# A change to a kernel

A Trainium2 kernel in Tile for eight cores. Each change is traced through the code before it is run; then its result is given, and at the end why.

## The inputs

From the reference program:

~~~python
kernel_name = 'mk_conv_preact_d2_conv_nchw64_dcf710'
~~~

The reference program's inputs, by name, type and shape, before any split over the cores:

~~~text
x: bfloat16 [32, 64, 128, 128]
L0_conv_weights1: bfloat16 [64, 64, 20, 20]
~~~

## The kernel

This version passes the check below.

~~~python
import ml_dtypes
import numpy as np
from contextlib import ExitStack
from concourse import mybir
from concourse.libnrt import PhysicalAddress, logical_to_physical_core_id
from concourse.kernels.custom_comms.operand import get_peer_info
ACT = mybir.ActivationFunctionType
ALU = mybir.AluOpType
BF = mybir.dt.bfloat16
F32 = mybir.dt.float32
N2 = 128 * 128
NM = 20
KM = 21
YGAIN = 1.0
def input_shard_spec():
    return {
        "x": (("core_a", "core_b", "hbm"), None, None, None),
        "L0_conv_weights1": (None, None, ("core_a", "core_b"), None),
    }
def _consts():
    th = 2 * np.pi / 128
    k = np.arange(KM)
    rp = np.arange(64)
    j = np.arange(128)
    cols, off = [], {}
    def put(name, a):
        a = np.asarray(a, np.float64).reshape(a.shape[0], -1)
        full = np.zeros((128, a.shape[1]))
        full[: a.shape[0]] = a
        off[name] = (sum(c.shape[1] for c in cols), a.shape[1])
        cols.append(full)
    def blk(m):
        z = np.zeros((128, 128))
        z[:64, :64] = m
        z[64:, 64:] = m
        return z
    f1 = np.zeros((2, 64, 2, 2, 2, KM))
    for h in range(2):
        for par in range(2):
            a = th * np.outer(2 * rp + par, k)
            f1[h, :, par, h, 0] = np.cos(a)
            f1[h, :, par, h, 1] = np.sin(a)
    put("F1", f1.reshape(128, -1))
    def perm(f):
        p = np.zeros((64, 64))
        p[f(rp) % 64, rp] = 1
        return blk(p)
    A, B, C = perm(lambda r: 64 - r), perm(lambda r: 63 - r), perm(lambda r: 62 - r)
    put("P0_0", A)
    put("P0_1", B)
    put("P1_0", -B)
    put("P1_1", -C)
    n_early = sum(c.shape[1] for c in cols)
    c2, s2 = np.cos(th * np.outer(j, k)), np.sin(th * np.outer(j, k))
    gg = np.zeros((128, KM, 2, 3, NM))
    phi = th * (np.arange(KM)[:, None] + np.arange(NM)[None, :])
    w1, w2 = 1 - np.sin(phi), np.cos(phi)
    cl, sl, ch, sh = c2[:, None, :NM], s2[:, None, :NM], c2[:, None, 1:], s2[:, None, 1:]
    gg[:, :, 0, 0], gg[:, :, 0, 1], gg[:, :, 0, 2] = -sh, w1 * cl - w2 * sl, cl
    gg[:, :, 1, 0], gg[:, :, 1, 1], gg[:, :, 1, 2] = -ch, -w1 * sl - w2 * cl, -sl
    put("GG", gg)
    I = np.eye(64)
    up = np.eye(64, k=1)
    dn = np.eye(64, k=-1)
    put("X2I", blk(2 * I))
    put("Se", blk(I + up))
    put("So", blk(I + dn))
    put("D_0", blk(up - I))
    put("D_1", blk(I - dn))
    put("D2_0", blk(2 * (up - I)))
    put("D2_1", blk(2 * (I - dn)))
    e0, e1 = np.zeros((64, 64)), np.zeros((64, 64))
    e0[0, 0] = 4
    e1[63, 63] = -4
    put("E_0", blk(e0))
    put("E_1", blk(e1))
    put("I64", I)
    hh = np.zeros((128, 128))
    hh[0:20], hh[32:52] = c2.T[:20], -s2.T[1:]
    hh[64:84], hh[96:116] = s2.T[:20], c2.T[1:]
    put("H", hh)
    b = np.zeros((2, 2, KM, 2, 2, 64))
    for h in range(2):
        for par in range(2):
            a = th * np.outer(k, 2 * rp + par)
            b[h, 0, :, par, h] = np.cos(a)
            b[h, 1, :, par, h] = -np.sin(a)
    put("B", b.reshape(4 * KM, -1))
    bfc, o1 = np.concatenate(cols, 1), dict(off)
    cols.clear()
    off.clear()
    hs = np.zeros((128, 2))
    hs[:64, 0] = 1
    hs[64:, 1] = 1
    put("hsel", hs)
    put("hselH", hs / 2)
    G = np.kron(np.eye(32), np.ones((2, 2)))
    put("G1", G)
    put("G2", (G - 4 * np.eye(64)) / (4 * N2))
    put("G3", 2 * np.eye(64) - G)
    put("G4", G / (2 * N2))
    ht = np.zeros((64, 128))
    ht[:32, :64] = 1
    ht[32:, 64:] = 1
    put("hselT", ht)
    put("Dm", np.concatenate([np.eye(32), np.eye(32)], 0))
    return bfc.astype(np.float32), o1, n_early, np.concatenate(cols, 1).astype(np.float32), dict(off)
def kernel(tc, ins, outs):
    nc = tc.nc
    x, wsh, out = ins["x"], ins["L0_conv_weights1"], outs[0]
    bfc, bo, ne, fc, fo = _consts()
    NB, CC, R = 4, 4, 2
    NT = 32 // CC
    T = NB * NT
    chunks = [(0, 1), (1, 1)] + [(t, 2) for t in range(2, T - 2, 2)] + [(T - 2, 1), (T - 1, 1)]
    NCH = len(chunks)
    RG = [list(range(8))]
    EN = mybir.EngineType
    with ExitStack() as es:
        P1 = lambda name, bufs: es.enter_context(tc.sbuf_pool(name=name, bufs=bufs))
        cp = P1("const", 1)
        xpool = P1("xin", 4)
        rp_ = P1("ring", 1)
        wk = P1("work", 2)
        sm = P1("small", 2)
        s1 = P1("single", 1)
        jp = P1("junk", 2)
        x3 = P1("xpp", 3)
        psA = es.enter_context(tc.psum_pool(name="psA", bufs=2))
        psY = es.enter_context(tc.psum_pool(name="psY", bufs=2))
        psG = es.enter_context(tc.psum_pool(name="psG", bufs=2))
        V, S_, T_, G_ = nc.vector, nc.scalar, nc.tensor, nc.gpsimd
        cb = cp.tile([128, bfc.shape[1]], BF, name="cb")
        cf = cp.tile([128, fc.shape[1]], F32, name="cf")
        bt = nc.inline_tensor(bfc.astype(ml_dtypes.bfloat16), name="bfconst")
        ft = nc.inline_tensor(fc, name="f32const")
        def K(name, p=128, a=0, n=None):
            o, w = bo[name]
            n = w - a if n is None else n
            return cb[0:p, o + a:o + a + n]
        def KF(name, p=128, a=0, n=None):
            o, w = fo[name]
            n = w - a if n is None else n
            return cf[0:p, o + a:o + a + n]
        X = [None] * NB
        def load(b, eng, parts=2):
            if X[b] is None:
                X[b] = xpool.tile([128, 32, 2, 128], BF, name="xt")
            n = 32 // parts
            for q in range(parts):
                for h in range(2):
                    eng.dma_start(
                        out=X[b][64 * h:64 * h + 64, n * q:n * q + n].rearrange("p c r w -> p c (r w)"),
                        in_=x[b, 32 * h + n * q:32 * h + n * q + n].rearrange("c (p r) w -> p c (r w)", r=2))
        es.enter_context(tc.manual_schedule(engines={EN.PE, EN.Activation, EN.DVE, EN.Pool, EN.SP}))
        S_.dma_start(cb[:, 0:ne], bt[:, 0:ne])
        load(0, nc.sync)
        nc.sync.dma_start(cb[:, ne:], bt[:, ne:])
        nc.sync.dma_start(cf[:], ft[:])
        wraw = xpool.tile([128, 32, 2, 128], BF, name="xt")
        wv = wraw[0:64].rearrange("p c r w -> p (c r w)")[:, 0:6400].rearrange("i (o k) -> i k o", k=100)
        nc.sync.dma_start(out=wv.rearrange("i k o -> i o k"), in_=wsh[:, :, :, :].rearrange("i o a k -> i o (a k)"))
        load(1, nc.sync)
        wr = cp.tile([64, 100, 64], BF, name="wr")
        eps8 = cp.tile([128, 1], F32, name="eps8")
        tiny = cp.tile([64, 1], F32, name="tiny")
        V.memset(eps8[:], 1e-8)
        V.memset(tiny[:], 1e-30)
        XR = cp.tile([64, 22, 32], BF, name="XR")
        V.memset(XR[:], 0.0)
        Mi = XR[:, 20:0:-1, 0:20]
        LL = [cp.tile([128, 32, 2, 2, KM], BF, name=f"L_{i}") for i in range(2)]
        for t in LL:
            V.memset(t[:], 0.0)
        ring = rp_.tile([128, 7, R, 2 * CC * 256], BF, name="ring")
        snd1 = [cp.tile([64, 8, 100], BF, name=f"snd1_{b}") for b in range(2)] * 2
        rcv1 = [cp.tile([64, 8, 100], BF, name=f"rcv1_{b}") for b in range(2)] * 2
        snd2 = [cp.tile([64, 8, 105], BF, name=f"snd2_{b}") for b in range(2)] * 2
        rcv2 = [cp.tile([64, 8, 105], BF, name=f"rcv2_{b}") for b in range(2)] * 2
        shared = [ring[:]] + [t[:] for t in rcv1[:2] + rcv2[:2]]
        cc = es.enter_context(tc.collective(replica_groups=RG, shared_outs=shared, sems=8 * R + 2 * NB))
        recv = [[cc.sems[p * R + s] for s in range(R)] for p in range(7)]
        cred = [cc.sems[7 * R + s] for s in range(R)]
        a2a = cc.sems[8 * R:]
        G_.tensor_copy(wr[:, 0:70], wv[:, 0:70])
        state, fw = {}, {}
        def start_fwd(b):
            if b not in fw:
                fw[b] = (s1.tile([128, 2 * KM, 64], BF, name="Ts"), sm.tile([128, 3, 32], F32, name="acc"))
            return fw[b]
        def sq_act(b, g):
            acc = start_fwd(b)[1]
            for c in (4 * g, 4 * g + 1):
                jk = jp.tile([128, 256], BF, name="ja")
                S_.activation(jk[:], X[b][:, c].rearrange("p r w -> p (r w)"), ACT.Square, accum_out=acc[:, 0, c:c + 1])
        def sq_dve(b, g):
            acc = start_fwd(b)[1]
            for c in (4 * g + 2, 4 * g + 3):
                xc = X[b][:, c].rearrange("p r w -> p (r w)")
                jk = jp.tile([128, 256], BF, name="jb")
                V.scalar_tensor_tensor(jk[:], in0=xc, scalar=1.0, in1=xc, op0=ALU.mult, op1=ALU.mult,
                                       accum_out=acc[:, 0, c:c + 1])
        def tp(b, g):
            xt, Ts, c0 = X[b], start_fwd(b)[0], 4 * g
            pt = psA.tile([128, 4, 84], F32, name="pa")
            for i in range(4):
                for par in range(2):
                    T_.matmul(pt[:, i, :], lhsT=xt[:, c0 + i, par, :], rhs=K("F1", a=84 * par, n=84),
                              start=par == 0, stop=par == 1)
            S_.copy(Ts[:].rearrange("p m (h c) -> p c h m", h=2)[:, c0:c0 + 4],
                    pt[:].rearrange("p c (h m) -> p c h m", h=2))
        def cr(b, g):
            xt, acc, c0 = X[b], start_fwd(b)[1], 4 * g
            pz = psY.tile([128, 4, 2, 64], F32, name="py")
            first = True
            for par in range(2):
                T_.matmul(pz[:, :, par, 1:64], lhsT=K(f"P0_{par}"), rhs=xt[:, c0:c0 + 4, par, 127:64:-1],
                          start=first, stop=False, skip_group_check=True)
                first = False
            for par in range(2):
                T_.matmul(pz[:, :, par, 0:63], lhsT=K(f"P1_{par}"), rhs=xt[:, c0:c0 + 4, par, 126:63:-1],
                          start=False, stop=par == 1, skip_group_check=True)
            for i in range(4):
                jk = jp.tile([128, 2, 64], BF, name="jc")
                V.scalar_tensor_tensor(jk[:], in0=pz[:, i], scalar=1.0, in1=xt[:, c0 + i, :, 0:64],
                                       op0=ALU.mult, op1=ALU.mult, accum_out=acc[:, 1, c0 + i:c0 + i + 1])
        def piece(b, g):
            sq_act(b, g)
            sq_dve(b, g)
            tp(b, g)
            cr(b, g)
        def fin1(b):
            xt = X[b]
            Ts, acc = fw[b]
            psp = psY.tile([128, 2, 2, 2, 32], F32, name="py")
            first = True
            for kind, mat in ((0, "P0"), (1, "P1")):
                for par in range(2):
                    for i in range(2):
                        T_.matmul(psp[:, kind, i, par, :], lhsT=K(f"{mat}_{par}"), rhs=xt[:, :, par, (0, 63)[kind] + 64 * i],
                                  start=first, stop=(kind, par, i) == (1, 1, 1), skip_group_check=True)
                        first = False
            sp = s1.tile([128, 32, 2, 2, 2], F32, name="sp")
            for kind in range(2):
                V.tensor_tensor(sp[:, :, kind], psp[:, kind].rearrange("p i r c -> p c r i"),
                                xt[:, :, :, 63 * kind:63 * kind + 65:64], ALU.mult)
            V.tensor_reduce(acc[:, 2, :], sp[:].rearrange("p c k r i -> p c (k r i)"), op=ALU.add, axis=mybir.AxisListType.X)
            Rw = sm.tile([64, KM, KM], F32, name="Rw")
            D = sm.tile([64, NM, NM], BF, name="D")
            pab = [psA.tile([64, 512], F32, name="pa") for _ in range(2)]
            for k1 in range(KM):
                bk, j = (0, k1) if k1 < 12 else (1, k1 - 12)
                for cs in range(2):
                    lt = Ts[:, KM * cs + k1, :]
                    a0 = (2 * k1 + cs) * 60
                    lo, hi = 0, 60
                    if k1 == 12:
                        T_.matmul(pab[0][:, 480:500], lhsT=lt, rhs=K("GG", a=a0, n=20), start=False, stop=cs == 1,
                                  skip_group_check=True)
                        lo = 20
                    if k1 == 20:
                        hi = 20
                    T_.matmul(pab[bk][:, 40 * j + lo:40 * j + hi], lhsT=lt, rhs=K("GG", a=a0 + lo, n=hi - lo),
                              start=k1 in (0, 12) and cs == 0, stop=k1 == 20 and cs == 1, skip_group_check=True)
            vr = [p[:, 20:500].rearrange("o (a t k) -> o a t k", t=2, k=NM) for p in pab]
            S_.copy(Rw[:, 0:12, 0:20], vr[0][:, :, 0])
            S_.copy(Rw[:, 12:20, 0:20], vr[1][:, 0:8, 0])
            S_.copy(Rw[:, 20, 0:20], Rw[:, 0, 0:20])
            S_.copy(Rw[:, :, 20:21], Rw[:, :, 0:1])
            S_.copy(D[:, 0:12], vr[0][:, :, 1])
            S_.copy(D[:, 12:20], vr[1][:, 0:8, 1])
            state[b] = (Rw, D, None)
        def fin2(b):
            Ts, acc = fw[b]
            Rw, D, _ = state[b]
            pst = psA.tile([64, 8], F32, name="pa")
            for q in range(3):
                T_.matmul(pst[:, q:q + 1], lhsT=KF(f"G{q + 1}", p=64), rhs=Rw[:, 0, 0:1], start=True, stop=True,
                          skip_group_check=True)
            for q, (rr, col, nm) in enumerate(((0, 3, "hsel"), (1, 3, "hsel"), (2, 3, "hselH"), (0, 4, "hsel"))):
                for h in range(2):
                    T_.matmul(pst[32 * h:32 * h + 32, col:col + 1], lhsT=acc[:, rr, :], rhs=KF(nm, a=h, n=1),
                              start=q == 0 or q == 3, stop=q >= 2, skip_group_check=True)
            st = sm.tile([64, 8], F32, name="st")
            EO = s1.tile([64, 4, 2, 100], BF, name="EO")
            def eo_(eo):
                V.tensor_tensor(
                    EO[:, :, eo].rearrange("i a (q k) -> i a q k", k=20),
                    Rw[:, 0:20, 0:20].rearrange("i (a q) k -> i a q k", a=4),
                    Rw[:, 20:0:-1, 20:0:-1].rearrange("i (a q) k -> i a q k", a=4),
                    ALU.add if eo == 0 else ALU.subtract)
            eo_(0)
            V.tensor_copy(st[:, 0:5], pst[:, 0:5])
            V.scalar_tensor_tensor(st[:, 5:6], in0=st[:, 0:1], scalar=st[:, 1:2], in1=st[:, 3:4], op0=ALU.mult, op1=ALU.add)
            V.tensor_scalar(st[:, 6:7], st[:, 5:6], 1e-30, None, ALU.max)
            S_.activation(st[:, 6:7], st[:, 6:7], ACT.Sqrt, scale=float(N2))
            eo_(1)
            V.tensor_copy(EO[:, 0, 0, 0:1], st[:, 2:3])
            V.reciprocal(st[:, 7:8], st[:, 6:7])
            V.tensor_scalar(snd1[b][:].rearrange("i r f -> i (r f)"), EO[:].rearrange("i a h f -> i (a h f)"), st[:, 7:8], None, ALU.mult)
            n1 = cc.remote_dma_broadcast_einops(rcv1[b][:], snd1[b][:], remote_sem=a2a[2 * b], rearrange="R P S F -> S P R F")
            cc.wait_inc(a2a[2 * b], n1, acquire=[rcv1[b][:]])
            state[b] = (Rw, D, st)
        def mix(b, qs):
            s4 = snd2[b][:].rearrange("o r (q k) -> o k q r", k=21)
            for q in qs:
                pm = psA.tile([64, 20, 8], F32, name="pa")
                for i in range(20):
                    T_.matmul(pm[:, i, :], lhsT=wr[:, 20 * q + i, :], rhs=rcv1[b][:, :, 20 * q + i], start=True, stop=True)
                (S_.copy if q % 2 else V.tensor_copy)(s4[:, 0:20, q, :], pm[:])
            if 4 in qs:
                V.tensor_copy(s4[:, 20], s4[:, 0])
                n2 = cc.remote_dma_broadcast_einops(rcv2[b][:], snd2[b][:], remote_sem=a2a[2 * b + 1], rearrange="R P S F -> S P R F")
                cc.wait_inc(a2a[2 * b + 1], n2, acquire=[rcv2[b][:]])
        def modes1(b):
            Rw, D, st = state[b]
            r2 = rcv2[b][:].rearrange("o (a h) (q k) -> o h a q k", h=2, k=21)
            U4, V4 = r2[:, 0], r2[:, 1]
            M4 = Mi.rearrange("o (a q) k -> o a q k", a=4)
            V.tensor_tensor(M4[:, :, 1:5], U4[:, :, 1:5, 0:20], V4[:, ::-1, 4:0:-1, 20:0:-1], ALU.subtract)
            V.tensor_tensor(M4[:, 1:4, 0], U4[:, 1:4, 0, 0:20], V4[:, 3:0:-1, 0, 20:0:-1], ALU.subtract)
            V.tensor_tensor(M4[:, 0, 0], U4[:, 0, 0, 0:20], V4[:, 0, 0, 20:0:-1], ALU.subtract)
            s2 = sm.tile([64, 16], F32, name="s2")
            jm = s1.tile([64, 20, 20], BF, name="jm")
            V.scalar_tensor_tensor(jm[:], in0=Mi, scalar=1.0, in1=Mi, op0=ALU.mult, op1=ALU.mult, accum_out=s2[:, 0:1])
            V.tensor_scalar(s2[:, 1:2], XR[:, 20, 0:1], 0.5 ** 0.5, None, ALU.mult)
            V.scalar_tensor_tensor(s2[:, 2:3], in0=s2[:, 1:2], scalar=s2[:, 1:2], in1=s2[:, 0:1], op0=ALU.mult, op1=ALU.add)
            S_.activation(s2[:, 3:4], s2[:, 2:3], ACT.Sqrt, scale=float(N2) ** 3 / YGAIN ** 2, bias=tiny[:, 0:1])
            jd = s1.tile([64, 20, 20], BF, name="jd")
            V.scalar_tensor_tensor(jd[:], in0=Mi, scalar=2.0, in1=D[:], op0=ALU.mult, op1=ALU.mult, accum_out=s2[:, 5:6])
            V.reciprocal(s2[:, 4:5], s2[:, 3:4])
            Is = sm.tile([64, 64], BF, name="Is")
            V.tensor_scalar(Is[:], K("I64", p=64), s2[:, 4:5], None, ALU.mult)
            state[b] = (Rw, D, st, s2, Is)
        def modes2(b):
            Is = state[b][4]
            L = LL[b % 2]
            XF = XR[:].rearrange("o r k -> o (r k)")
            for g in range(3):
                pl = psA.tile([64, 7, 64], F32, name="pa")
                for i in range(7):
                    o = 32 * (20 - 7 * g - i)
                    T_.matmul(pl[:, i, :], lhsT=XF[:, o:o + 64], rhs=Is[:], start=True, stop=True)
                src_ = pl[:].rearrange("p u (h c) -> p u h c", h=2)
                for uv in range(2):
                    dst_ = L[64 * uv:64 * uv + 64, :, :, uv, 7 * g:7 * g + 7].rearrange("p c h u -> p u h c")
                    (S_.copy if uv == 0 else V.tensor_copy)(dst_, src_)
        def stats1(b):
            Rw, D, st, s2, Is = state[b]
            V.tensor_scalar(s2[:, 6:7], s2[:, 4:5], float(N2), None, ALU.mult)
            V.tensor_tensor(s2[:, 8:9], s2[:, 2:3], s2[:, 4:5], ALU.mult)
            V.scalar_tensor_tensor(s2[:, 7:8], in0=s2[:, 5:6], scalar=s2[:, 4:5], in1=st[:, 4:5], op0=ALU.mult, op1=ALU.add)
            V.scalar_tensor_tensor(s2[:, 10:11], in0=XR[:, 20, 0:1], scalar=s2[:, 6:7], in1=Rw[:, 0, 0:1], op0=ALU.mult, op1=ALU.add)
            V.scalar_tensor_tensor(s2[:, 11:12], in0=s2[:, 8:9], scalar=s2[:, 6:7], in1=s2[:, 7:8], op0=ALU.mult, op1=ALU.add)
            pg = psA.tile([64, 2], F32, name="pa")
            T_.matmul(pg[:], lhsT=KF("G4", p=64), rhs=s2[:, 10:12], start=True, stop=True)
            V.tensor_copy(s2[:, 12:14], pg[:])
            D2 = sm.tile([64, 2, 32], F32, name="D2")
            V.tensor_tensor(s2[:, 14:15], s2[:, 12:13], s2[:, 12:13], ALU.mult)
            V.tensor_scalar(D2[:, 0], KF("Dm", p=64), s2[:, 12:13], None, ALU.mult)
            V.tensor_tensor(s2[:, 14:15], s2[:, 13:14], s2[:, 14:15], ALU.subtract)
            V.tensor_scalar(s2[:, 14:15], s2[:, 14:15], 0.0, 1e-5, ALU.max, ALU.add)
            V.reciprocal(s2[:, 15:16], s2[:, 14:15])
            V.tensor_scalar(D2[:, 1], KF("Dm", p=64), s2[:, 15:16], None, ALU.mult)
            state[b] = D2
        def stats2(b):
            D2 = state[b]
            pb = psA.tile([128, 2, 32], F32, name="pa")
            T_.matmul(pb[:], lhsT=KF("hselT", p=64), rhs=D2[:], start=True, stop=True)
            mub = sm.tile([128, 32], BF, name="mub")
            r2b = sm.tile([128, 32], F32, name="r2b")
            V.tensor_copy(mub[:], pb[:, 0])
            V.tensor_copy(r2b[:], pb[:, 1])
            state[b] = (mub, r2b)
        tiles = {}
        def A_(t):
            b, c0 = t // NT, t % NT * CC
            L = LL[b % 2]
            pu = psA.tile([84, 4, 128], F32, name="pa")
            for i in range(4):
                T_.matmul(pu[:, i, :], lhsT=L[:, c0 + i].rearrange("p h v u -> p (h v u)"), rhs=K("H"), start=True, stop=True)
            U = wk.tile([84, 4, 128], BF, name="U")
            S_.copy(U[:], pu[:])
            tiles[t] = U
        def B_(t):
            b, c0 = t // NT, t % NT * CC
            U = tiles[t]
            xp = x3.tile([128, 4, 2, 132], BF, name="xp")
            for par in range(2):
                py = psY.tile([128, 4, 128], F32, name="py")
                T_.matmul(py[:], lhsT=K("B", p=84, a=128 * par, n=128), rhs=U[:], start=True, stop=True)
                V.tensor_tensor(xp[:, :, par, 1:129], py[:], X[b][:, c0:c0 + 4, par, :], ALU.add)
            if t == 0:
                stats2(0)
            mub, r2b = state[b]
            V.tensor_copy(xp[:, :, :, 0:130:129], mub[:, c0:c0 + 4].unsqueeze(2).unsqueeze(3).to_broadcast([128, 4, 2, 2]))
            d = wk.tile([128, 4, 2, 128], BF, name="d")
            V.tensor_tensor(d[:], xp[:, :, :, 2:130], xp[:, :, :, 0:128], ALU.subtract)
            tiles[t] = [xp, d, None, [None, None]]
        def G1_(t, par):
            b, c0 = t // NT, t % NT * CC
            mub, r2b = state[b]
            xp, d, s, pgs = tiles[t]
            pg = psG.tile([128, 2, 512], F32, name="pg")
            sm_, do_ = (("X2I", "Se"), ("So", "X2I"))[par]
            o = 1 - par
            T_.matmul(pg[:, 1], lhsT=K(f"D2_{par}"), rhs=xp[:, :, o, 1:129], start=True, stop=False)
            T_.matmul(pg[:, 1], lhsT=K(f"D_{par}"), rhs=xp[:, :, o, 0:128], start=False, stop=False)
            T_.matmul(pg[:, 1], lhsT=K(f"D_{par}"), rhs=xp[:, :, o, 2:130], start=False, stop=False)
            T_.matmul(pg[:, 1], lhsT=K(f"E_{par}"), rhs=mub[:, c0:c0 + 4].unsqueeze(2).to_broadcast([128, 4, 128]),
                      start=False, stop=True)
            T_.matmul(pg[:, 0], lhsT=K(sm_), rhs=d[:, :, 0, :], start=True, stop=False)
            T_.matmul(pg[:, 0], lhsT=K(do_), rhs=d[:, :, 1, :], start=False, stop=True)
            pgs[par] = pg
        def Sq(t, par):
            if par == 0:
                tiles[t][2] = wk.tile([128, 4, 2, 128], BF, name="s")
            xp, d, s, pgs = tiles[t]
            sq = wk.tile([128, 2, 512], BF, name="sq")
            S_.activation(sq[:], pgs[par][:], ACT.Square)
            V.tensor_tensor(s[:, :, par, :], sq[:, 0].rearrange("p (c w) -> p c w", c=4),
                            sq[:, 1].rearrange("p (c w) -> p c w", c=4), ALU.add)
        def tail(t):
            b, c0 = t // NT, t % NT * CC
            mub, r2b = state[b]
            xp, d, s, _ = tiles.pop(t)
            for g in range(2):
                sv = s[:, 2 * g:2 * g + 2].rearrange("p c r w -> p (c r w)")
                S_.activation(sv, sv, ACT.Sqrt, scale=r2b[:, c0 + 2 * g:c0 + 2 * g + 1], bias=eps8[:, 0:1])
            V.tensor_tensor(X[b][:, c0:c0 + 4], s[:], xp[:, :, :, 1:129], ALU.add)
            for i, (t0, n) in enumerate(chunks):
                if t0 + n - 1 == t:
                    exchange(i, t0, n)
        def exchange(i, t0, n):
            b, c0, nc_ = t0 // NT, t0 % NT * CC, n * CC
            s = i % R
            ot = X[b][:, c0:c0 + nc_].rearrange("p c r w -> p c (r w)")
            def dst(p, h):
                return out[4 * p + b, 32 * h + c0:32 * h + c0 + nc_].rearrange("c (p r) w -> p c (r w)", r=2)
            for arm in tc.SwitchCoreId([EN.Pool, EN.SP], n=128):
                rank = arm.logical % 8
                base = arm.logical - rank
                def phys(r):
                    return PhysicalAddress.from_phys(logical_to_physical_core_id(base + r, arm.node_id_4), node_id=arm.node_id_4)
                if rank == 0:
                    for h in range(2):
                        nc.sync.dma_start(out=dst(0, h), in_=ot[64 * h:64 * h + 64])
                    for p in range(7):
                        sl = ring[:, p, s, 0:nc_ * 256]
                        n_in = get_peer_info(phys(p + 1), arm.pa).peer_dma_mask.bit_count()
                        cc.wait_inc(recv[p][s], n_in, acquire=[sl])
                        for h in range(2):
                            nc.sync.dma_start(out=dst(p + 1, h), in_=sl[64 * h:64 * h + 64].rearrange("p (c w) -> p c w", c=nc_))
                    u = i - 1
                    if u >= 0 and u + R < NCH:
                        for p in range(7):
                            info = get_peer_info(arm.pa, phys(p + 1))
                            cc.remote_sem_update(cred[u % R], pid=info.peer_pid, routing_id=info.peer_routing_id,
                                                 dma_engine_mask=1 << (info.peer_dma_mask.bit_length() - 1),
                                                 release=[ring[:, p, u % R]])
                else:
                    info = get_peer_info(arm.pa, phys(0))
                    if i >= R:
                        cc.wait_inc(cred[s], 1, block_collective=True)
                    cc.remote_dma(ring[:, rank - 1, s, 0:nc_ * 256], ot.rearrange("p c w -> p (c w)"),
                                  remote_sem=recv[rank - 1][s], pid=info.peer_pid,
                                  routing_id=info.peer_routing_id, dma_engine_mask=info.peer_dma_mask)
        for g in range(8):
            piece(0, g)
        fin1(0)
        fin2(0)
        for g in range(2):
            piece(1, g)
        S_.copy(wr[:, 70:100], wv[:, 70:100])
        mix(0, (0, 1, 2, 3, 4))
        load(2, S_)
        for g in range(2, 8):
            sq_act(1, g)
            if g < 5:
                sq_dve(1, g)
        for g in range(2, 4):
            tp(1, g)
            cr(1, g)
        load(3, S_)
        modes1(0)
        modes2(0)
        for g in range(4, 6):
            tp(1, g)
        A_(0)
        stats1(0)
        B_(0)
        A_(1)
        def pieces(b, *gs):
            for g in gs:
                piece(b, g)
        def late(b, *gs):
            for g in gs:
                if g >= 5:
                    sq_dve(b, g)
                if g >= 6:
                    tp(b, g)
                cr(b, g)
        work = {
            (0, 0): [lambda: late(1, 4, 5)],
            (0, 1): [lambda: late(1, 6, 7), lambda: fin1(1)],
            (0, 2): [lambda: fin2(1)],
            (0, 3): [lambda: pieces(2, 0, 1)],
            (0, 4): [lambda: mix(1, (0, 1, 2))],
            (0, 5): [lambda: mix(1, (3, 4)), lambda: pieces(2, 2)],
            (0, 6): [lambda: pieces(2, 3, 4), lambda: modes1(1)],
            (1, 0): [lambda: pieces(2, 5, 6)],
            (1, 1): [lambda: pieces(2, 7), lambda: fin1(2)],
            (1, 2): [lambda: fin2(2)],
            (1, 3): [lambda: pieces(3, 0, 1)],
            (1, 4): [lambda: mix(2, (0, 1, 2))],
            (1, 5): [lambda: mix(2, (3, 4)), lambda: pieces(3, 2)],
            (1, 6): [lambda: pieces(3, 3, 4), lambda: modes1(2)],
            (2, 0): [lambda: pieces(3, 5, 6)],
            (2, 1): [lambda: pieces(3, 7), lambda: fin1(3)],
            (2, 2): [lambda: fin2(3)],
            (2, 4): [lambda: mix(3, (0, 1, 2))],
            (2, 5): [lambda: mix(3, (3, 4))],
            (2, 6): [lambda: modes1(3)],
        }
        for t in range(T):
            b, q = divmod(t, NT)
            if q == NT - 1 and b + 1 < NB:
                modes2(b + 1)
                stats1(b + 1)
                A_(t + 1)
                stats2(b + 1)
            if t > 0:
                Sq(t - 1, 1)
            if t + 1 < T:
                B_(t + 1)
            if t > 1 or t == 0:
                pass
            for f in work.get((b, q), []):
                if t > 0:
                    f()
            if t > 0:
                tail(t - 1)
            G1_(t, 0)
            Sq(t, 0)
            if t + 2 < T and (t + 2) % NT:
                A_(t + 2)
            G1_(t, 1)
            if t == 0:
                for f in work[(0, 0)]:
                    f()
        Sq(T - 1, 1)
        tail(T - 1)
~~~

## The check

Each version is built for the chip and then run in the instruction-level simulator with its race detector on. The run must end, and the outputs must be finite and agree with the reference within bounds. A version can fail by a data race, a semaphore race, a deadlock, NaN or inf, wrong values, a read of memory that it has not written, or a refusal by the build. The simulator fills memory that was never written with NaN and refuses most reads of bytes that still belong to an earlier tile. Tile gives a tile its slot at its first write; tiles of one tag take their slots in the order in which the code first writes them, while other ready work may be reordered; a deadlock over slots is found when the kernel is built.

## Change 1, to the kernel above

~~~diff
--- before.py
+++ after.py
@@ -418,6 +418,10 @@
             xp, d, s, pgs = tiles[t]
             sq = wk.tile([128, 2, 512], BF, name="sq")
             S_.activation(sq[:], pgs[par][:], ACT.Square)
+            pgs[par] = sq
+        def Ad(t, par):
+            xp, d, s, pgs = tiles[t]
+            sq = pgs[par]
             V.tensor_tensor(s[:, :, par, :], sq[:, 0].rearrange("p (c w) -> p c w", c=4),
                             sq[:, 1].rearrange("p (c w) -> p c w", c=4), ALU.add)
         def tail(t):
@@ -427,7 +431,7 @@
             for g in range(2):
                 sv = s[:, 2 * g:2 * g + 2].rearrange("p c r w -> p (c r w)")
                 S_.activation(sv, sv, ACT.Sqrt, scale=r2b[:, c0 + 2 * g:c0 + 2 * g + 1], bias=eps8[:, 0:1])
-            V.tensor_tensor(X[b][:, c0:c0 + 4], s[:], xp[:, :, :, 1:129], ALU.add)
+            G_.tensor_tensor(X[b][:, c0:c0 + 4], s[:], xp[:, :, :, 1:129], ALU.add)
             for i, (t0, n) in enumerate(chunks):
                 if t0 + n - 1 == t:
                     exchange(i, t0, n)
@@ -490,63 +494,61 @@
         stats1(0)
         B_(0)
         A_(1)
-        def pieces(b, *gs):
-            for g in gs:
-                piece(b, g)
         def late(b, *gs):
-            for g in gs:
-                if g >= 5:
-                    sq_dve(b, g)
-                if g >= 6:
-                    tp(b, g)
-                cr(b, g)
-        work = {
-            (0, 0): [lambda: late(1, 4, 5)],
-            (0, 1): [lambda: late(1, 6, 7), lambda: fin1(1)],
-            (0, 2): [lambda: fin2(1)],
-            (0, 3): [lambda: pieces(2, 0, 1)],
-            (0, 4): [lambda: mix(1, (0, 1, 2))],
-            (0, 5): [lambda: mix(1, (3, 4)), lambda: pieces(2, 2)],
-            (0, 6): [lambda: pieces(2, 3, 4), lambda: modes1(1)],
-            (1, 0): [lambda: pieces(2, 5, 6)],
-            (1, 1): [lambda: pieces(2, 7), lambda: fin1(2)],
-            (1, 2): [lambda: fin2(2)],
-            (1, 3): [lambda: pieces(3, 0, 1)],
-            (1, 4): [lambda: mix(2, (0, 1, 2))],
-            (1, 5): [lambda: mix(2, (3, 4)), lambda: pieces(3, 2)],
-            (1, 6): [lambda: pieces(3, 3, 4), lambda: modes1(2)],
-            (2, 0): [lambda: pieces(3, 5, 6)],
-            (2, 1): [lambda: pieces(3, 7), lambda: fin1(3)],
-            (2, 2): [lambda: fin2(3)],
-            (2, 4): [lambda: mix(3, (0, 1, 2))],
-            (2, 5): [lambda: mix(3, (3, 4))],
-            (2, 6): [lambda: modes1(3)],
-        }
+            return [lambda g=g: ((tp(b, g) if g >= 6 else None), cr(b, g)) for g in gs]
+        def pcs(b, *gs):
+            return [lambda g=g: (tp(b, g), cr(b, g)) for g in gs]
+        pre, work = {}, {}
+        work[0, 0] = late(1, 4, 5)
+        pre[0, 0] = [lambda: sq_dve(1, 5)]
+        work[0, 1] = late(1, 6, 7) + [lambda: fin1(1)]
+        pre[0, 1] = [lambda: sq_dve(1, 6), lambda: sq_dve(1, 7)]
+        for b in range(3):
+            if b:
+                work[b, 1] = work.get((b, 1), []) + [lambda b=b: fin1(b + 1)]
+            work[b, 2] = [lambda b=b: fin2(b + 1)]
+            work[b, 4] = [lambda b=b: mix(b + 1, (0, 1, 2))]
+            work[b, 5] = [lambda b=b: mix(b + 1, (3, 4))]
+            work[b, 6] = [lambda b=b: modes1(b + 1)]
+            work[b, 7] = [lambda b=b: stats1(b + 1)]
+            if b < 2:
+                for (p, c), gs in (((b, 3), (0, 1)), ((b, 5), (2,)), ((b, 6), (3,)), ((b, 7), (4,)),
+                                   ((b + 1, 0), (5, 6)), ((b + 1, 1), (7,))):
+                    work[p, c] = pcs(b + 2, *gs) + work.get((p, c), [])
+                    pre[p, c] = [lambda b=b, g=g: (sq_dve(b + 2, g), sq_act(b + 2, g)) for g in gs] + pre.get((p, c), [])
+        def run(tab, key):
+            for f in tab.get(key, []):
+                f()
         for t in range(T):
             b, q = divmod(t, NT)
-            if q == NT - 1 and b + 1 < NB:
+            last = q == NT - 1
+            if last and b + 1 < NB:
                 modes2(b + 1)
-                stats1(b + 1)
-                A_(t + 1)
-                stats2(b + 1)
+            run(pre, (b, q))
             if t > 0:
                 Sq(t - 1, 1)
-            if t + 1 < T:
+                Ad(t - 1, 1)
+            if t + 1 < T and not last:
                 B_(t + 1)
-            if t > 1 or t == 0:
-                pass
-            for f in work.get((b, q), []):
-                if t > 0:
-                    f()
+            if q == 0 and t > 0:
+                run(work, (b, q))
             if t > 0:
                 tail(t - 1)
             G1_(t, 0)
             Sq(t, 0)
+            if q != 0:
+                run(work, (b, q))
+            if last and t + 1 < T:
+                A_(t + 1)
             if t + 2 < T and (t + 2) % NT:
                 A_(t + 2)
+            Ad(t, 0)
             G1_(t, 1)
             if t == 0:
-                for f in work[(0, 0)]:
-                    f()
+                run(work, (b, q))
+            if last and t + 1 < T:
+                stats2(b + 1)
+                B_(t + 1)
         Sq(T - 1, 1)
+        Ad(T - 1, 1)
         tail(T - 1)
~~~

### Trace

1. The diff, hunk by hunk.
- `Sq` is split. The ACT square into `sq` stays, and `pgs[par] = sq` replaces the PSUM tile in the list. The DVE add into `s` moves to the new `Ad`.
- In `tail`, the add into `X[b]` moves from `V` to `G_`.
- The `work` table is rebuilt. `sq_dve`/`sq_act` move to a new `pre` table, `tp`/`cr` stay in `work`, and `stats1` gets key (b,7).
- The main loop is reordered. `work` runs after `Sq(t, 0)` for q != 0. On the last tile of a block, `A_(t+1)` follows the work, and `stats2` and `B_(t+1)` come at the end. The tags affected in order include sq, s, xp, d, U, pa, py, pg, mub and r2b.

2. `Sq`/`Ad`: does every `Ad` find `sq` and `s`? `G1_(t,0)` sets `pgs[0]=pg`, `Sq(t,0)` creates `s` and replaces the entry with `sq`, and `Ad(t,0)` reads it. `G1_(t,1)` sets `pgs[1]=pg`, and the next trip runs `Sq(t,1)` then `Ad(t,1)`. The end has `Sq(T - 1, 1)`, `Ad(T - 1, 1)`, `tail(T - 1)`. `tail(t-1)` pops the entry after both halves of `s` are written. Names and bytes match.

3. Slots of sq (2) and s (2). At trip t the order is sq(t-1,1), its `Ad`, sq(t,0), the work, its `Ad`. Sq(t,0) takes the slot of sq(t-1,0), which `Ad(t-1,0)` read one trip earlier. No work item uses tag sq. s(t) is first written in `Ad(t,0)`, and the slot of s(t-2) was freed by the Pool add of `tail(t-2)`, one trip before. The DVE now waits on Pool there, but on an earlier Pool instruction.

4. pg (2 tiles of two banks): `G1_(t,0)` needs pg(t-1,0), read by `Sq(t-1,0)`. `G1_(t,1)` needs pg(t-1,1), read by `Sq(t-1,1)` at the head of trip t. Both readers precede. The eight banks (2 + 2 + 4) are as before.

5. U (2), xp (3), d (2) at a block edge, t=7. Trip 6 makes no U, since (6+2)%8 is 0. U(7) was read by `B_(7)` in trip 6. Trip 7 runs `A_(8)`, then `A_(9)` because 9%8=1, so U(8) and U(9) fill two slots before `B_(8)` reads U(8). Neither needs a later release: U(6) and U(7) are already read. Trip 8 runs `B_(9)` and then `A_(10)`, which takes U(8)'s slot. xp: `B_(8)` at the end of trip 7 coexists with xp(7), and xp(6) was last read by `tail(6)` in trip 7. In a middle trip, `B_(t+1)` holds xp(t-1), xp(t), xp(t+1), exactly three, with xp(t-2) freed by `tail(t-2)`. d(t+1) takes d(t-1), last read by `G1_(t-1,1)`. No slot cycle arises.

6. pa and py: could a work item hold them across another? `tp`, `cr`, `mix`, `modes2`, `stats1`, `stats2`, `A_` and `B_` each evacuate their tile before returning. `fin1` takes two pa tiles and reads both out in its own body. Since each list item is called whole, no overlap beyond two exists.

7. The tables by hand.
- (0,0): `cr(1,4)`, `cr(1,5)`, with pre `sq_dve(1,5)`. The prologue already did `tp` 4 and 5 and `sq_dve` up to 4.
- (0,1): pre `sq_dve` 6 and 7; work tp/cr 6, 7, then `fin1(1)`.
- Block 2: (0,3) 0,1; (0,5) 2; (0,6) 3; (0,7) 4; (1,0) 5,6; (1,1) 7. At b=1, `work.get((b, 1), []) + [fin1(2)]` appends after group 7.
- Block 3 repeats this: (1,3) to (2,1), ending in `fin1(3)`.

All eight groups are covered, so every `acc` column is written before `fin2`. The `b=b, g=g` defaults and the arguments of `pcs`/`late` bind the right values.

8. Ts has one slot. Does Ts(2) get written while Ts(1) is needed? `pre` at (0,3) writes `acc` but not Ts; the first write of Ts(2) is `tp(2,0)` in the work of (0,3). `fin1(1)` at (0,1) was the last reader of Ts(1), since `fin2` only unpacks it. This closes, also for block 3.

9. `state` through a block edge. At (0,6) `modes1(1)` stores five items. Trip 7 starts with `modes2(1)`, which reads item 4. Its work list is `pcs(2,4)` then `stats1(1)`, which stores D2. After `G1_(7,1)`, `stats2(1)` stores (mub, r2b), then `B_(8)` reads it. XR is next overwritten by `modes1(2)` at (1,6). `tail(7)` in trip 8 uses `state[0]`. mub(2) at t=15 reuses mub(0), whose readers ended earlier (r2b(0)'s last is `tail(7)`). Nothing is read under a missing name.

10. The Pool add: operands `s`, `xp` and `X[b]` are all bf16 in SBUF, partition plus at most three free dims, so GpSimd's lack of a PSUM port is not hit. The odd start `1:129` is 2 bytes off a word, and the Trainium skill's SBUF page requires only element alignment. GpSimd does elementwise work slower, with fp32 arithmetic, so the bf16 result stays within rounding.

11. Is the Pool write ordered before its readers? In `exchange`, rank 0 reads `ot` by `nc.sync.dma_start`, a tracked cross-engine access. Other ranks read it in `cc.remote_dma`. The Trainium skill's GPSIMD page warns that the eight cores are not held by program order and that a wait on the completion semaphore is needed. Here the access is a tracked `X[b]` region passed as the source, so the dependency is derived from that access rather than taken from the queue. How the library attaches that wait inside a switch arm is not printed; the printed lines show no bypass of tracking.

12. Can the add on Pool close a deadlock with the credits? Assume Pool is the engine that stops. A sender at exchange i waits `cred[s]`, sent by rank 0 at exchange i-1 (u = i-2). Exchange 2 needs the credit of u=0, sent at rank 0's exchange 1. Rank 0's exchange i-1 needs the senders' chunk i-1, already sent before they stop. The add for a later tail sits behind the wait, but rank 0's earlier adds do not need it. The broadcasts of `fin2` and `mix` are at the same code point on all cores, and their waits need only earlier sends. All waits point backward. The last guard, `u + R < NCH`, leaves the counts as they were.

13. Receive-buffer reuse: `fin2(2)` at (1,2) refills rcv1[0], read by `mix(0)` before snd2(0) went out. `mix(2)` at (1,5) refills rcv2[0], read by `modes1(0)` ahead of `fin2(1)` on the DVE queue. The relative order fin2, mix, modes1 is unchanged, and no semaphore of `cc` gains an increment.

14. Weighing: no slot, name, coverage or credit fault was found. The riskiest new access is the Pool write of `X[b][:, c0:c0 + 4]` read by `cc.remote_dma` on the same chunk. It is closed by the tracked operand `ot`, and the pass forecast carries the residual doubt of that wait's unseen form.

Verdict before the run: it passes the check (chance of passing: 80 in 100).

### Result

The version passed the check.

## Why change 1 passed

A near version read memory that it had not written, or went out of bounds:

~~~text
concourse.bass_interp.WorkerFailure: Worker process crashed during simulation: 1 (exit code 1), 2 (exit code 1), 3 (exit code 1), 4 (exit code 1), 5 (exit code 1), 6 (exit code 1), 7 (exit code 1), 8 (exit code 1)
Worker 1 raised RuntimeError: Attempt to read data for sbuf tensor Ts_2258 (id: 198) accessed memory that's potentially conflicting with
- Ts_512 (line 189, id: 97)
(The other workers' errors are in this exception's `raised`, and on stderr.)
~~~

From that version to this one:

~~~diff
--- before.py
+++ after.py
@@ -506,5 +506,5 @@
         for b in range(3):
             if b:
-                work[b, 1] = [lambda b=b: fin1(b + 1)]
+                work[b, 1] = work.get((b, 1), []) + [lambda b=b: fin1(b + 1)]
             work[b, 2] = [lambda b=b: fin2(b + 1)]
             work[b, 4] = [lambda b=b: mix(b + 1, (0, 1, 2))]
~~~

The easiest place to break was the rebuilt `work` table, where two writers share the keys (1,1) and (2,1). In the loop, b=0 stores `pcs(2, 7)` under (1,1) and b=1 stores `pcs(3, 7)` under (2,1). The next pass then reaches the `fin1` line for that same key. `work[b, 1] = work.get((b, 1), []) + [lambda b=b: fin1(b + 1)]` keeps the stored group 7 and puts `fin1` after it. So `tp` and `cr` of all eight groups run before `fin1`.

The near version assigned `[lambda b=b: fin1(b + 1)]` alone, so group 7 of blocks 2 and 3 vanished: channels 28 to 31 of `Ts` and of `acc[:, 1]` went unwritten. `fin1` multiplies by whole rows `Ts[:, KM * cs + k1, :]`. Pool `single` has one buffer, so the missing channels still held an earlier block's bytes. The message reports a read of `Ts_2258` in conflict with `Ts_512`. `Ts_2258` is likely block 2's tile, since its `fin1` comes first.

The rule that a read of an earlier tile's bytes is refused comes from the stated check and the message; the lost list entry comes from the code. `pre` never lost its group 7, and (0,1) was guarded by `if b:`.

The trace in hindsight. The forecast was right. Step 7 decided it: "At b=1, `work.get((b, 1), []) + [fin1(2)]` appends after group 7", so all eight groups are written. Step 8 adds the single `Ts` slot, where a missing group would show.

Step 3 is false in "At trip t the order is sq(t-1,1), its `Ad`, sq(t,0), the work, its `Ad`": at t=8 and 16 the work runs before `tail(t-1)` and `Sq(t,0)`, and at t=0 it runs after `G1_(0,1)`; from t=24 on there is no work. Its slot conclusion stands, because no work item uses tag sq.

Step 11 rested on library code not printed. The result shows that the simulator accepted the Pool add feeding `cc.remote_dma`; the chip was not run.

To carry over. When a hand-written schedule table becomes one filled in a loop, list for each key every assignment in loop order and check that a later one extends the earlier entry, then count that each group is written before the step that reads the whole tile.
